# A change to a kernel

A Trainium2 kernel in Tile. Each change is traced through the code before it is run; then its result is given, and at the end why.

## The inputs

From the reference program:

~~~python
kernel_name = 'mk_conv_attn_hybrid_d4_conv_nchw256_e68af1'
~~~

The reference program's inputs, by name, type and shape:

~~~text
x: float32 [4, 256, 32, 32]
L0_conv_norm_g: float32 [256]
L0_conv_norm_b: float32 [256]
L0_conv_in_w: float32 [772, 256]
L0_conv_conv_w: float32 [512, 4]
L0_conv_conv_b: float32 [512]
L0_conv_dt_bias: float32 [4]
L0_conv_A_log: float32 [4]
L0_conv_Dp: float32 [4]
L0_conv_rms_w: float32 [256]
L0_conv_out_w: float32 [256, 256]
L0_conv_se1_w: float32 [64, 256]
L0_conv_se1_b: float32 [64]
L0_conv_se2_w: float32 [256, 64]
L0_conv_se2_b: float32 [256]
L1_conv_g_w: float32 [1, 256]
L1_conv_g_b: float32 [1]
L1_conv_theta_w: float32 [1, 256]
L1_conv_theta_b: float32 [1]
L1_conv_phi_w: float32 [1, 256]
L1_conv_phi_b: float32 [1]
L1_conv_w_w: float32 [256, 1]
L1_conv_w_b: float32 [256]
L1_conv_bn_gamma: float32 [256]
L1_conv_bn_beta: float32 [256]
L2_attn_Wq: float32 [256, 256]
L2_attn_bq: float32 [256]
L2_attn_Wk: float32 [256, 256]
L2_attn_bk: float32 [256]
L2_attn_Wv: float32 [256, 256]
L2_attn_bv: float32 [256]
L2_ffn_Wg: float32 [256, 8]
L2_ffn_bg: float32 [8]
L2_ffn_W1: float32 [8, 256, 1024]
L2_ffn_b1: float32 [8, 1024]
L2_ffn_W2: float32 [8, 1024, 256]
L2_ffn_b2: float32 [8, 256]
L3_attn_W_qk: float32 [2, 256, 256]
L3_attn_b_qk: float32 [2, 256]
L3_attn_W_v: float32 [256, 256]
L3_attn_b_v: float32 [256]
L3_attn_gamma: float32 [256]
L3_attn_beta: float32 [256]
L3_ffn_U_i: float32 [256, 256]
L3_ffn_V_i: float32 [256, 256]
L3_ffn_b_i: float32 [256]
L3_ffn_U_f: float32 [256, 256]
L3_ffn_V_f: float32 [256, 256]
L3_ffn_b_f: float32 [256]
L3_ffn_U_c: float32 [256, 256]
L3_ffn_V_c: float32 [256, 256]
L3_ffn_b_c: float32 [256]
L3_ffn_U_o: float32 [256, 256]
L3_ffn_V_o: float32 [256, 256]
L3_ffn_b_o: float32 [256]
~~~

## The kernel

This version passes the check below. Parts that the changes do not touch are left out, as marked.

~~~python
from contextlib import ExitStack
from types import SimpleNamespace
import concourse.bass as bass
import concourse.tile as tile
from concourse import mybir
from concourse._compat import with_exitstack
from concourse.masks import make_identity, make_lower_triangular, make_upper_triangular
F32 = mybir.dt.float32
AF = mybir.ActivationFunctionType
ALU = mybir.AluOpType
AX = mybir.AxisListType
PSUM = bass.MemoryType.PSUM
P = 128
B = 4
L = 1024
T = B * L
D = 256
C = D // P
W = 512
NBLK = T // W
BPI = L // W
NT = T // P
TPI = L // P
TPB = W // P
EPS = 1e-5
NH = 4
HD = 64
NXBC = 4
DCONV = 4
NSE = 64
E = 8
HID = 1024
NHC = HID // P
NG = 3
NJ = 4
COLS = {
    "norm_g": 2, "norm_b": 2, "conv_w": 16, "conv_b": 4, "rms_w": 2, "se1_b": 1, "se2_b": 2,
    "g_w": 2, "theta_w": 2, "phi_w": 2, "w_w": 2, "w_b": 2, "bn_gamma": 2, "bn_beta": 2,
    "bq": 2, "bk": 2, "b1": 64, "b_qk": 4, "gamma": 2, "beta": 2,
}
ROWS = {
# ... lines 42 to 44 left out
NCOL = sum(COLS.values())
NROW = sum(ROWS.values())
NW = {"w_l0": 260 + 512 + 256 + 64, "w_l2": 768 + 8, "w_l3": 768, "w_u": 768, "w_v": 768}
ZDT = D + NH
def _bc(ap, axis, n):
    a = ap.unsqueeze(axis)
    shape = list(a.shape)
    shape[axis] = n
    return a.to_broadcast(shape)
def _setup(s):
    nc = s.nc
    s.x = s.const.tile([P, C, B, L], F32, name="x")
# ... lines 57 to 59 left out
    s.xt = s.x.rearrange("p c b l -> p c (b l)")
    cols = s.const.tile([P, NCOL], F32, name="cols")
    nc.scalar.dma_start(cols, s.d["cols"])
    rows = s.const.tile([P, NROW], F32, name="rows")
    nc.scalar.dma_start(rows, s.d["rows"].to_broadcast([P, NROW]))
    s.col, s.row = {}, {}
    for held, sizes, src in ((s.col, COLS, cols), (s.row, ROWS, rows)):
        at = 0
# ... lines 68 to 70 left out
    s.ident = s.const.tile([P, P], F32, name="ident")
    make_identity(nc, s.ident)
    s.upper = s.const.tile([P, P], F32, name="upper")
    make_upper_triangular(nc, s.upper, diag=True)
    s.lower = s.const.tile([P, P], F32, name="lower")
    make_lower_triangular(nc, s.lower, diag=False)
    s.ones = s.const.tile([P, P], F32, name="ones")
    nc.vector.memset(s.ones, 1.0)
    s.avg = s.const.tile([P, P], F32, name="avg")
    nc.vector.memset(s.avg, 1.0 / D)
    s.avg_row = s.const.tile([P, 2 * NBLK - 1], F32, name="avg_row")
    nc.vector.memset(s.avg_row, 0.0)
    nc.vector.memset(s.avg_row[:, NBLK - 1 : NBLK], 1.0 / D)
    s.spread = s.const.tile([NBLK, NBLK, P], F32, name="spread")
    nc.vector.tensor_copy(s.spread, _bc(s.ident[:NBLK, :NBLK], 2, P))
    s.rank = s.const.tile([P, E], F32, name="rank")
    for e in range(E):
        nc.vector.memset(s.rank[:, e : e + 1], float(E - e))
    s.eps = s.const.tile([P, 1], F32, name="eps")
    nc.vector.memset(s.eps, EPS)
def _weights(s, name):
    w = s.wpool.tile([P, C, NW[name]], F32, name=name, tag="w")
    s.nc.scalar.dma_start(w, s.d[name].rearrange("(k p) n -> p k n", p=P))
    return w
def _layernorm(s, u, block=None):
    block = block or (lambda i: u[:, :, bass.ts(i, W)])
    nc = s.nc
    with ExitStack() as ctx:
        pool = ctx.enter_context(s.tc.tile_pool(name="ln", bufs=2))
        ps = ctx.enter_context(s.tc.tile_pool(name="ln_ps", bufs=2, space=PSUM))
        ps1 = ctx.enter_context(s.tc.tile_pool(name="ln_ps1", bufs=1, space=PSUM))
        var = ps1.tile([NBLK, W], F32, name="var")
        for i in range(NBLK):
            t = bass.ts(i, W)
            mean = ps.tile([P, W], F32, name="mean")
            for k in range(C):
                nc.tensor.matmul(mean, s.avg, s.xt[:, k, t], start=k == 0, stop=k == C - 1)
            nc.vector.tensor_sub(block(i), s.xt[:, :, t], _bc(mean, 1, C))
            sq = pool.tile([P, C, W], F32, name="sq")
            nc.scalar.activation(sq, block(i), AF.Square)
            for k in range(C):
                nc.tensor.matmul(
                    var,
                    s.avg_row[:, NBLK - 1 - i : 2 * NBLK - 1 - i],
                    sq[:, k, :],
                    start=i == 0 and k == 0,
                    stop=i == NBLK - 1 and k == C - 1,
                )
        std = pool.tile([NBLK, W], F32, name="std", bufs=1)
        nc.scalar.activation(std, var, AF.Sqrt, bias=s.eps[:NBLK])
        rstd = pool.tile([NBLK, W], F32, name="rstd", bufs=1)
        nc.vector.reciprocal(rstd, std)
        for i in range(NBLK):
            wide = ps.tile([P, W], F32, name="wide")
            nc.tensor.matmul(wide, s.spread[:, i, :], rstd, start=True, stop=True)
            nc.vector.tensor_mul(block(i), block(i), _bc(wide, 1, C))
def _layer0(s):
# ... lines 128 to 131 left out
    with ExitStack() as ctx:
        keep = ctx.enter_context(tc.tile_pool(name="l0_keep", bufs=1))
        se2 = keep.tile([NSE, D], F32, name="se2")
        nc.scalar.dma_start(se2, s.d["w_se2"])
        xbc = keep.tile([P, NXBC, B, DCONV - 1 + L], F32, name="xbc")
        nc.gpsimd.memset(xbc[:, :, :, : DCONV - 1], 0.0)
        zs = keep.tile([P, NT, D], F32, name="zs")
        dtr = keep.tile([P, NT, NH], F32, name="dtr")
        with ExitStack() as proj:
            upool = proj.enter_context(tc.tile_pool(name="l0_u", bufs=1))
            u = upool.tile([P, C, T], F32, name="u")
# ... lines 143 to 148 left out
            ps = proj.enter_context(tc.tile_pool(name="l0_ps", bufs=4, space=PSUM))
            for i in range(NBLK):
                b, t0 = divmod(i * W, L)
                for m in range(NXBC):
                    px = ps.tile([P, W], F32, name="px")
# ... lines 154 to 163 left out
                for n in range(i * TPB, (i + 1) * TPB):
                    pz = ps.tile([P, ZDT], F32, name="pz")
# ... lines 166 to 172 left out
        with tc.tile_pool(name="l0_conv", bufs=2) as pool:
            for b in range(B):
                for m in range(NXBC):
                    acc = pool.tile([P, L], F32, name="acc")
# ... lines 177 to 187 left out
        dt, decay, total, tail = _decays(s, keep, dtr)
        _scan(s, xbc, zs, dt, decay, total, tail)
        _out_and_se(s, zs, w_out, w_se1, se2)
def _decays(s, keep, dtr):
    nc, tc = s.nc, s.tc
    shape = [P, NT, NH]
    dt = keep.tile(shape, F32, name="dt")
    a = keep.tile(shape, F32, name="a")
    head = keep.tile(shape, F32, name="head")
    total = keep.tile(shape, F32, name="total")
    tail = keep.tile(shape, F32, name="tail")
    with ExitStack() as ctx:
        pool = ctx.enter_context(tc.tile_pool(name="dec", bufs=1))
        ps = ctx.enter_context(tc.tile_pool(name="dec_ps", bufs=3, space=PSUM))
        e = pool.tile(shape, F32, name="e")
        nc.vector.scalar_tensor_tensor(e, dtr, -1.0, dtr, ALU.mult, ALU.max)
        nc.scalar.activation(e, e, AF.Exp, scale=-1.0)
        e1 = pool.tile(shape, F32, name="e1")
        nc.vector.tensor_scalar_add(e1, e, 1.0)
        num = pool.tile(shape, F32, name="num")
        nc.scalar.activation(num, e1, AF.Ln)
        none = pool.tile(shape, F32, name="none")
        nc.vector.tensor_single_scalar(none, e1, 1.0, ALU.is_equal)
        nc.vector.tensor_add(num, num, none)
        den = pool.tile(shape, F32, name="den")
# ... lines 213 to 217 left out
        na = pool.tile([P, NH], F32, name="na")
        nc.scalar.activation(na, s.row["A_log"], AF.Exp)
        nc.vector.scalar_tensor_tensor(a, dt, -1.0, _bc(na, 1, NT), ALU.mult, ALU.mult)
        flat = a.rearrange("p n h -> p (n h)")
        for mat, dst in ((s.upper, head), (s.ones, total), (s.lower, tail)):
            p = ps.tile([P, NT * NH], F32, name="p")
# ... lines 224 to 227 left out
def _scan(s, xbc, zs, dt, decay, total, tail):
# ... lines 229 to 231 left out
    with ExitStack() as ctx:
        keep = ctx.enter_context(tc.tile_pool(name="ssm_state", bufs=1))
        pool = ctx.enter_context(tc.tile_pool(name="ssm", bufs=2))
        ps = ctx.enter_context(tc.tile_pool(name="ssm_ps", bufs=2, space=PSUM))
        states = [keep.tile([P, NH, HD], F32, name=f"state{b}") for b in range(B)]
        for c in range(TPI):
            t = slice(off + c * P, off + (c + 1) * P)
            for b in range(B):
# ... lines 240 to 242 left out
                ptr = ps.tile([P, 4, P], F32, name="ptr")
# ... lines 244 to 246 left out
                xb = pool.tile([P, 3, P], F32, name="xb")
                nc.scalar.copy(xb, ptr[:, :3, :])
                gm = pool.tile([P, P], F32, name="gm")
                nc.vector.tensor_mul(gm, ptr[:, 3, :], s.upper)
                xh = xb[:, :2, :].rearrange("p c (h d) -> p (c h) d", d=HD)
                au = pool.tile([P, NH, P], F32, name="au")
                nc.gpsimd.tensor_mul(au, _bc(s.upper, 1, NH), _bc(a[:, n, :], 2, P))
                pd = ps.tile([P, NH, P], F32, name="pd")
                nc.tensor.matmul(pd, s.lower, au, start=True, stop=True)
                m_h = pool.tile([P, NH, P], F32, name="m_h")
                nc.scalar.activation(m_h, pd, AF.Exp)
                nc.vector.tensor_mul(m_h, m_h, _bc(gm, 1, NH))
                xdt = pool.tile([P, NH, HD], F32, name="xdt")
                nc.gpsimd.tensor_mul(xdt, xh, _bc(dt[:, n, :], 2, HD))
                py = ps.tile([P, NH, HD], F32, name="py")
                for h in range(NH):
                    nc.tensor.matmul(py[:, h, :], m_h[:, h, :], xdt[:, h, :], start=True, stop=True)
                y = pool.tile([P, NH, HD], F32, name="y")
                nc.gpsimd.tensor_mul(y, xh, _bc(s.row["Dp"], 2, HD))
                nc.vector.tensor_add(y, y, py)
                xw = pool.tile([P, NH, HD], F32, name="xw")
                nc.gpsimd.tensor_mul(xw, xh, _bc(tail[:, n, :], 2, HD))
                pst = ps.tile([P, 2, NH, HD], F32, name="pst")
                if c > 0:
                    nc.tensor.matmul(pst[:, 0], cT, state, start=True, stop=True)
                    y_in = pool.tile([P, NH, HD], F32, name="y_in")
# ... lines 273 to 282 left out
def _out_and_se(s, y, w_out, w_se1, se2):
    nc, tc = s.nc, s.tc
    with ExitStack() as ctx:
        keep = ctx.enter_context(tc.tile_pool(name="out_keep", bufs=1))
        pool = ctx.enter_context(tc.tile_pool(name="out", bufs=2))
        ps = ctx.enter_context(tc.tile_pool(name="out_ps", bufs=2, space=PSUM))
        ss = keep.tile([P, NT], F32, name="ss")
        for n in range(NT):
            sq = pool.tile([P, D], F32, name="sq")
            nc.scalar.activation(sq, y[:, n, :], AF.Square, accum_out=ss[:, n : n + 1])
        rstd = keep.tile([P, NT], F32, name="rstd")
        nc.scalar.activation(rstd, ss, AF.Sqrt, bias=s.eps, scale=1.0 / D)
        nc.vector.reciprocal(rstd, rstd)
        o = keep.tile([P, C, T], F32, name="o")
        part = keep.tile([P, C, NBLK], F32, name="part")
        for i in range(NBLK):
            yT = pool.tile([P, C, W], F32, name="yT")
            for n in range(i * TPB, (i + 1) * TPB):
                nc.vector.tensor_scalar_mul(y[:, n, :], y[:, n, :], rstd[:, n : n + 1])
            for k in range(C):
                pt = ps.tile([P, TPB, P], F32, name="pt")
# ... lines 304 to 308 left out
            for m in range(C):
                po = ps.tile([P, W], F32, name="po")
# ... lines 311 to 317 left out
        pooled = keep.tile([P, C, B], F32, name="pooled")
# ... lines 319 to 322 left out
        p1 = ps.tile([NSE, B], F32, name="p1", bufs=1)
        for k in range(C):
            nc.tensor.matmul(p1, w_se1[:, k, :], pooled[:, k, :], start=k == 0, stop=k == C - 1)
        hdn = keep.tile([NSE, B], F32, name="hdn")
        nc.scalar.activation(hdn, p1, AF.Relu, bias=s.col["se1_b"][:NSE])
        for m in range(C):
            p2 = ps.tile([P, B], F32, name="p2", bufs=1)
            nc.tensor.matmul(p2, se2[:, bass.ts(m, P)], hdn, start=True, stop=True)
            att = pool.tile([P, B], F32, name="att")
# ... lines 332 to 337 left out
def _layer1(s):
    nc, tc = s.nc, s.tc
    with ExitStack() as ctx:
        keep = ctx.enter_context(tc.tile_pool(name="l1_keep", bufs=1))
        pool = ctx.enter_context(tc.tile_pool(name="l1", bufs=2))
        ps = ctx.enter_context(tc.tile_pool(name="l1_ps", bufs=2, space=PSUM))
        wide = {}
        for name in ("theta", "phi", "g"):
            wide[name] = keep.tile([P, C, P], F32, name=f"{name}_wide")
# ... lines 347 to 350 left out
        y = keep.tile([P, B, L], F32, name="y")
        dot = keep.tile([P, NBLK], F32, name="dot")
        for i in range(NBLK):
            b, t0 = divmod(i * W, L)
            p = {}
            for name in ("theta", "phi", "g"):
                p[name] = ps.tile([P, W], F32, name=f"p_{name}")
# ... lines 358 to 365 left out
            phi = pool.tile([P, W], F32, name="phi")
# ... lines 367 to 370 left out
        dots = keep.tile([P, B], F32, name="dots")
# ... lines 372 to 376 left out
        for c in range(C):
            wy = pool.tile([P, NBLK, W], F32, name="wy")
# ... lines 379 to 389 left out
def _batchnorm(s, pool, v, gamma):
    nc = s.nc
    n = v.shape[1]
    stats = pool.tile([P, n, nc.vector.BN_STATS_DIM], F32, name=f"bn_stats{n}")
    for i in range(n):
        nc.vector.bn_stats(stats[:, i, :], v[:, i, :])
    mv = pool.tile([P, 2], F32, name=f"bn_mv{n}")
    nc.vector.bn_aggr(mv, stats.rearrange("p n d -> p (n d)"))
    scale = pool.tile([P, 1], F32, name=f"bn_scale{n}")
# ... lines 399 to 402 left out
def _layer2_attention(s):
    nc, tc = s.nc, s.tc
    w = _weights(s, "w_l2")
    s.w_gate = w[:, :, 768:776]
    scale = D**-0.5
    with ExitStack() as ctx:
        keep = ctx.enter_context(tc.tile_pool(name="l2_keep", bufs=1))
        u = keep.tile([P, C, T], F32, name="u")
        _layernorm(s, u)
        pool = ctx.enter_context(tc.tile_pool(name="l2", bufs=2))
        small = ctx.enter_context(tc.tile_pool(name="l2_small", bufs=4))
        ps = ctx.enter_context(tc.tile_pool(name="l2_ps", bufs=2, space=PSUM))
        for b in range(B):
            qk = pool.tile([P, 2, C, L], F32, name="qk")
            for j, bias in enumerate(("bq", "bk")):
                for m in range(C):
                    for i in range(BPI):
                        p = ps.tile([P, W], F32, name="p_mm")
# ... lines 421 to 430 left out
            v = pool.tile([P, TPI, D], F32, name="v")
            for n in range(TPI):
                p = ps.tile([P, W], F32, name="p_mm")
# ... lines 434 to 439 left out
            for i in range(BPI):
                prT = pool.tile([P, TPI, W], F32, name="prT")
                for j in range(TPB):
                    q0 = i * W + j * P
                    p_s = ps.tile([P, BPI, W], F32, name="p_s")
# ... lines 445 to 450 left out
                    top = small.tile([P, 1], F32, name="top")
                    nc.vector.tensor_reduce(top, p_s, AX.XY, ALU.max)
                    nc.vector.tensor_scalar_mul(top, top, -scale)
                    pr = pool.tile([P, L], F32, name="pr")
                    total = small.tile([P, 1], F32, name="total")
# ... lines 456 to 461 left out
                    for g in range(TPI // TPB):
                        p_t = ps.tile([P, TPB, P], F32, name="p_t")
# ... lines 464 to 472 left out
                for m in range(C):
                    p = ps.tile([P, W], F32, name="p_mm")
# ... lines 475 to 481 left out
def _route(s, keep, u):
    nc, tc = s.nc, s.tc
    gate = keep.tile([P, NT, E], F32, name="gate")
    with ExitStack() as ctx:
        pool = ctx.enter_context(tc.tile_pool(name="route", bufs=1))
        ps = ctx.enter_context(tc.tile_pool(name="route_ps", bufs=1, space=PSUM))
        pl = ps.tile([P, NT, E], F32, name="pl")
        for n in range(NT):
            for k in range(C):
                nc.tensor.matmul(
                    pl[:, n, :], u[:, k, bass.ts(n, P)], s.w_gate[:, k, :],
                    start=k == 0, stop=k == C - 1,
                )
        lg = pool.tile([P, NT, E], F32, name="lg")
        nc.vector.tensor_add(lg, pl, _bc(s.row["bg"], 1, NT))
        tops, picks = [], []
        for i in range(2):
            top = pool.tile([P, NT], F32, name=f"top{i}")
            nc.vector.tensor_reduce(top, lg, AX.X, ALU.max)
            pick = pool.tile([P, NT, E], F32, name=f"pick{i}")
            nc.vector.tensor_tensor(pick, lg, _bc(top, 2, E), ALU.is_equal)
            nc.vector.tensor_mul(pick, pick, _bc(s.rank, 1, NT))
            first = pool.tile([P, NT], F32, name=f"first{i}")
            nc.vector.tensor_reduce(first, pick, AX.X, ALU.max)
            nc.vector.tensor_tensor(pick, pick, _bc(first, 2, E), ALU.is_equal)
            if i == 0:
                nc.vector.scalar_tensor_tensor(lg, pick, -3.0e38, lg, ALU.mult, ALU.add)
            tops.append(top)
            picks.append(pick)
        second = pool.tile([P, NT], F32, name="second")
        nc.vector.tensor_sub(second, tops[1], tops[0])
        nc.scalar.activation(second, second, AF.Exp)
        first = pool.tile([P, NT], F32, name="first")
        nc.vector.tensor_scalar_add(first, second, 1.0)
        nc.vector.reciprocal(first, first)
        nc.vector.tensor_mul(second, second, first)
        nc.vector.tensor_mul(gate, picks[0], _bc(first, 2, E))
        nc.vector.tensor_mul(picks[1], picks[1], _bc(second, 2, E))
        nc.vector.tensor_add(gate, gate, picks[1])
    return gate
def _layer2_experts(s):
    nc, tc = s.nc, s.tc
    with ExitStack() as ctx:
        keep = ctx.enter_context(tc.tile_pool(name="moe_keep", bufs=1))
        wp = ctx.enter_context(tc.tile_pool(name="moe_w", bufs=2))
        b2 = keep.tile([E, D], F32, name="b2")
        nc.scalar.dma_start(b2, s.d["b2"])
        def load(e):
            w1 = wp.tile([P, C, HID], F32, name="w1")
            nc.sync.dma_start(w1, s.d["w1"][e].rearrange("(k p) n -> p k n", p=P))
            w2 = wp.tile([P, NHC, D], F32, name="w2")
            nc.sync.dma_start(w2, s.d["w2"][e].rearrange("(k p) n -> p k n", p=P))
            return w1, w2
        held = load(0)
        u = keep.tile([P, C, T], F32, name="u")
        acc = keep.tile([P, NT, D], F32, name="acc")
        _layernorm(s, u)
        gate = _route(s, keep, u)
        with ExitStack() as body:
            hp = body.enter_context(tc.tile_pool(name="moe_h", bufs=2))
            ps = body.enter_context(tc.tile_pool(name="moe_ps", bufs=4, space=PSUM))
            for e in range(E):
                w1, w2 = held
                if e + 1 < E:
                    held = load(e + 1)
                for i in range(NBLK):
                    hT = hp.tile([P, NHC, W], F32, name="hT")
                    for m in range(NHC):
                        ph = ps.tile([P, W], F32, name="ph")
                        for k in range(C):
                            nc.tensor.matmul(
                                ph, w1[:, k, bass.ts(m, P)], u[:, k, bass.ts(i, W)],
                                start=k == 0, stop=k == C - 1,
                            )
                        nc.scalar.activation(
                            hT[:, m, :], ph, AF.Gelu,
                            bias=s.col["b1"][:, e * NHC + m : e * NHC + m + 1],
                        )
                    for j in range(TPB):
                        n = i * TPB + j
                        po = ps.tile([P, D], F32, name="po")
                        for m in range(NHC):
                            nc.tensor.matmul(
                                po, hT[:, m, bass.ts(j, P)], w2[:, m, :],
                                start=m == 0, stop=m == NHC - 1,
                            )
                        g = gate[:, n, e : e + 1]
                        if e == 0:
                            nc.vector.tensor_scalar_mul(acc[:, n, :], po, g)
                        else:
                            nc.vector.scalar_tensor_tensor(
                                acc[:, n, :], po, g, acc[:, n, :], ALU.mult, ALU.add
                            )
        with ExitStack() as tail:
            pool = tail.enter_context(tc.tile_pool(name="moe_t", bufs=2))
            ps = tail.enter_context(tc.tile_pool(name="moe_t_ps", bufs=2, space=PSUM))
            for i in range(NBLK):
                pg = ps.tile([E, TPB, P], F32, name="pg")
                for j in range(TPB):
                    nc.tensor.transpose(pg[:, j, :], gate[:, i * TPB + j, :], s.ident)
                gT = pool.tile([E, W], F32, name="gT")
                nc.scalar.copy(gT, pg.rearrange("e j q -> e (j q)"))
                for m in range(C):
                    p = ps.tile([P, W], F32, name="p")
                    nc.tensor.matmul(p, b2[:, bass.ts(m, P)], gT, start=True, stop=False)
                    for j in range(TPB):
                        nc.tensor.matmul(
                            p[:, bass.ts(j, P)], acc[:, i * TPB + j, bass.ts(m, P)], s.ident,
                            start=False, stop=j == TPB - 1,
                        )
                    xs = s.xt[:, m, bass.ts(i, W)]
                    nc.vector.tensor_add(xs, xs, p)
def _layer3_attention(s):
    nc, tc = s.nc, s.tc
    w = _weights(s, "w_l3")
    with ExitStack() as ctx:
        keep = ctx.enter_context(tc.tile_pool(name="l3_keep", bufs=1))
        u = keep.tile([P, C, T], F32, name="u")
        _layernorm(s, u)
        q = keep.tile([P, C, T], F32, name="q")
        lam = keep.tile([P, C, B, D], F32, name="lam")
        with ExitStack() as body:
            pool = body.enter_context(tc.tile_pool(name="l3", bufs=2))
            ps = body.enter_context(tc.tile_pool(name="l3_ps", bufs=2, space=PSUM))
            ps1 = body.enter_context(tc.tile_pool(name="l3_ps1", bufs=1, space=PSUM))
            for b in range(B):
                key = pool.tile([P, C, L], F32, name="key")
                for j in range(2):
                    for m in range(C):
                        for i in range(BPI):
                            t = slice(b * L + i * W, b * L + (i + 1) * W)
                            p = ps.tile([P, W], F32, name="p_mm")
# ... lines 614 to 622 left out
                top = pool.tile([P, C], F32, name="top")
                nc.vector.tensor_reduce(top, key, AX.X, ALU.max, negate=True)
                total = pool.tile([P, C], F32, name="total")
# ... lines 626 to 633 left out
                pl = [ps1.tile([P, D], F32, name=f"p_lam{m}") for m in range(C)]
                for n in range(TPI):
                    p_k = ps.tile([P, C, P], F32, name="p_k")
                    for m in range(C):
                        nc.tensor.transpose(p_k[:, m, :], key[:, m, bass.ts(n, P)], s.ident)
                    kt = pool.tile([P, C, P], F32, name="kt")
                    nc.scalar.copy(kt, p_k)
                    p_v = ps.tile([P, D], F32, name="p_v")
# ... lines 642 to 646 left out
                    v = pool.tile([P, D], F32, name="v")
# ... lines 648 to 652 left out
        pool = ctx.enter_context(tc.tile_pool(name="l3_bn", bufs=2))
        ps = ctx.enter_context(tc.tile_pool(name="l3_bn_ps", bufs=4, space=PSUM))
# ... lines 655 to 658 left out
            nc.vector.tensor_scalar_add(v, v, s.col["beta"][:, m : m + 1])
        for b in range(B):
            for i in range(BPI):
                t = slice(b * L + i * W, b * L + (i + 1) * W)
                for m in range(C):
                    p = ps.tile([P, W], F32, name="p_o")
# ... lines 665 to 670 left out
def _layer3_lstm(s):
# ... lines 672 to 674 left out
    S = C * B
    Q = NG * C * 32
    SB = P // B
    with ExitStack() as ctx:
        keep = ctx.enter_context(tc.tile_pool(name="lstm_keep", bufs=1))
        xg = keep.tile([P, L // SB, NJ * Q], F32, name="xg")
        bias = s.row["b_lstm"]
# ... lines 682 to 685 left out
        with ExitStack() as proj:
            upool = proj.enter_context(tc.tile_pool(name="lstm_u", bufs=1))
            u = upool.tile([P, C, T], F32, name="u")
            ub = u.rearrange("p c (l b) -> p c b l", b=B)
            _layernorm(s, u, lambda i: ub[:, :, i // BPI, i % BPI * W : (i % BPI + 1) * W])
            ps = proj.enter_context(tc.tile_pool(name="lstm_u_ps", bufs=4, space=PSUM))
            for i in range(L // SB):
                for n in range(2):
                    cols = slice(n * 2 * Q, (n + 1) * 2 * Q)
                    p = ps.tile([P, 2 * Q], F32, name="p")
# ... lines 696 to 701 left out
        hp = ctx.enter_context(tc.tile_pool(name="lstm_h", bufs=1))
        pool = ctx.enter_context(tc.tile_pool(name="lstm", bufs=3))
        ps = ctx.enter_context(tc.tile_pool(name="lstm_ps", bufs=1, space=PSUM))
        hs = hp.tile([P, L, S], F32, name="hs")
        parts = [slice(0, 2 * C * 32), slice(2 * C * 32, Q)]
        pre = [
            [ps.tile([P, v.stop - v.start], F32, name=f"pre{i}{n}") for n, v in enumerate(parts)]
            for i in range(2)
        ]
        tri = [hp.tile([P, 52], F32, name=f"tri{i}") for i in range(2)]
# ... lines 712 to 717 left out
        def inject(t):
            i, r = divmod(t, SB)
            for p, v in zip(pre[t % 2], parts):
                for j in range(NJ):
                    nc.tensor.matmul(
                        p[32 * j : 32 * j + B, :], s.ident[:, r * B : (r + 1) * B],
                        xg[:, i, j * Q + v.start : j * Q + v.stop], start=True, stop=t == 0,
                    )
        inject(0)
        for t in range(L):
# ... lines 728 to 739 left out
            col = pool.tile([P, 2 * C, 32], F32, name="col")
# ... lines 741 to 747 left out
            row = pool.tile([P, C * 32], F32, name="row")
            nc.scalar.activation(row, pre[t % 2][1], AF.Tanh)
            scan = pool.tile([P, 3 * S], F32, name="scan")
# ... lines 751 to 754 left out
            tc_ = pool.tile([P, S], F32, name="tc_")
            nc.scalar.activation(tc_, cell, AF.Tanh)
            gate = pool.tile([P, C, 32], F32, name="gate")
# ... lines 758 to 773 left out
def _store(s):
    for b in range(B):
        for c in range(C):
            s.nc.sync.dma_start(s.out[b, c * P : (c + 1) * P, :], s.x[:, c, b, :])
PHASES = [
# ... lines 779 to 782 left out
def conv_attn_hybrid_kernel(ctx: ExitStack, tc: tile.TileContext, d: dict, out: bass.AP):
    s = SimpleNamespace(tc=tc, nc=tc.nc, d=d, out=out)
    s.const = ctx.enter_context(tc.tile_pool(name="const", bufs=1))
    s.wpool = ctx.enter_context(tc.tile_pool(name="weights", bufs=2))
    for phase in PHASES:
        phase(s)
def _layout(inputs):
    import numpy as np
    i = {k: np.asarray(v) for k, v in inputs.items()}
    l0, l1, l2 = (
        {k[len(p) :]: v for k, v in i.items() if k.startswith(p)}
        for p in ("L0_conv_", "L1_conv_", "L2_attn_")
    )
    moe, l3, lstm = (
        {k[len(p) :]: v for k, v in i.items() if k.startswith(p)}
        for p in ("L2_ffn_", "L3_attn_", "L3_ffn_")
    )
    def chunks(v):
        return v.reshape(-1, P).T
    def gates(name):
        v = np.stack([lstm[f"{name}_{g}"].reshape(-1, C, NJ, 32) for g in ("c", "i", "o")])
        return v.transpose(1, 3, 0, 2, 4).reshape(v.shape[1], -1)
    se1_b = np.zeros((P, 1), l0["se1_b"].dtype)
    se1_b[:NSE, 0] = l0["se1_b"]
    cols = {
# ... lines 808 to 811 left out
        "bq": chunks(l2["bq"]), "bk": chunks(l2["bk"]), "b1": chunks(moe["b1"]),
        **{k: chunks(l3[k]) for k in ("b_qk", "gamma", "beta")},
    }
    rows = {
        **{k: l0[k] for k in ("dt_bias", "A_log", "Dp")},
        **{k: l1[k] for k in ("g_b", "theta_b", "phi_b")},
        "bv": l2["bv"], "bg": moe["bg"], "b_v": l3["b_v"],
        "b_lstm": gates("b")[0],
    }
    in_w = l0["in_w"].T
    arrays = {
# ... lines 823 to 830 left out
        "w1": moe["W1"], "w2": moe["W2"], "b2": moe["b2"],
# ... lines 832 to 836 left out
def kernel(**inputs):
# ... lines 838 to 841 left out
    for name, a in _layout(inputs).items():
        arrays[f"in_{name}_dram"] = a
        d[name] = nc.dram_tensor(
            f"in_{name}_dram", a.shape, mybir.dt.from_np(a.dtype), kind="ExternalInput"
        ).ap()
    out = nc.dram_tensor("out_0_dram", (B, D, L), F32, kind="ExternalOutput").ap()
# ... lines 848 to 852 left out
~~~

## The check

Each version is built for the chip and then run in the instruction-level simulator with its race detector on. The run must end, and the outputs must be finite and agree with the reference within bounds. A version can fail by a data race, a semaphore race, a deadlock, NaN or inf, wrong values, a read of memory that it has not written, or a refusal by the build. The simulator fills memory that was never written with NaN and refuses most reads of bytes that still belong to an earlier tile. Tile gives a tile its slot at its first write; tiles of one tag take their slots in the order in which the code first writes them, while other ready work may be reordered; a deadlock over slots is found when the kernel is built.

## Change 1, to the kernel above

~~~diff
--- before.py
+++ after.py
@@ -6,10 +6,12 @@
 from concourse._compat import with_exitstack
 from concourse.masks import make_identity, make_lower_triangular, make_upper_triangular
 F32 = mybir.dt.float32
+I32 = mybir.dt.int32
 AF = mybir.ActivationFunctionType
 ALU = mybir.AluOpType
 AX = mybir.AxisListType
 PSUM = bass.MemoryType.PSUM
+DRAM = bass.MemoryType.DRAM
 P = 128
 B = 4
 L = 1024
@@ -31,12 +33,18 @@
 E = 8
 HID = 1024
 NHC = HID // P
+TW = 256
+TILES = (2 * T + E * (TW - 1)) // TW
+ROW = D + E + 1
+NMOE = C * HID + NHC * D + NHC + D
+FILL = 2
+ROUTES = 2
 NG = 3
 NJ = 4
 COLS = {
     "norm_g": 2, "norm_b": 2, "conv_w": 16, "conv_b": 4, "rms_w": 2, "se1_b": 1, "se2_b": 2,
     "g_w": 2, "theta_w": 2, "phi_w": 2, "w_w": 2, "w_b": 2, "bn_gamma": 2, "bn_beta": 2,
-    "bq": 2, "bk": 2, "b1": 64, "b_qk": 4, "gamma": 2, "beta": 2,
+    "bq": 2, "bk": 2, "b_qk": 4, "gamma": 2, "beta": 2,
 }
 ROWS = {
     "dt_bias": 4, "A_log": 4, "Dp": 4, "g_b": 1, "theta_b": 1, "phi_b": 1,
@@ -88,6 +96,18 @@
         nc.vector.memset(s.rank[:, e : e + 1], float(E - e))
     s.eps = s.const.tile([P, 1], F32, name="eps")
     nc.vector.memset(s.eps, EPS)
+    dram = s.dram
+    s.order = dram.tile([E * T, ROW], F32, name="order")
+    s.acc = dram.tile([T + TW, D], F32, name="acc")
+    zero = s.const.tile([P, FILL * ROW], F32, name="zero")
+    nc.gpsimd.memset(zero, 0.0)
+    for i in range(E * T // (P * FILL)):
+        nc.sync.dma_start(
+            s.order[i * P * FILL : (i + 1) * P * FILL, :].rearrange("(p f) r -> p (f r)", p=P), zero
+        )
+    nc.sync.dma_start(
+        s.acc[T:, :].rearrange("(p f) r -> p (f r)", p=P), zero[:, : TW // P * D]
+    )
 def _weights(s, name):
     w = s.wpool.tile([P, C, NW[name]], F32, name=name, tag="w")
     s.nc.scalar.dma_start(w, s.d[name].rearrange("(k p) n -> p k n", p=P))
@@ -479,118 +499,286 @@
                         )
                     xs = s.x[:, m, b, bass.ts(i, W)]
                     nc.vector.tensor_add(xs, xs, p)
-def _route(s, keep, u):
-    nc, tc = s.nc, s.tc
-    gate = keep.tile([P, NT, E], F32, name="gate")
-    with ExitStack() as ctx:
-        pool = ctx.enter_context(tc.tile_pool(name="route", bufs=1))
-        ps = ctx.enter_context(tc.tile_pool(name="route_ps", bufs=1, space=PSUM))
-        pl = ps.tile([P, NT, E], F32, name="pl")
-        for n in range(NT):
-            for k in range(C):
-                nc.tensor.matmul(
-                    pl[:, n, :], u[:, k, bass.ts(n, P)], s.w_gate[:, k, :],
-                    start=k == 0, stop=k == C - 1,
-                )
-        lg = pool.tile([P, NT, E], F32, name="lg")
-        nc.vector.tensor_add(lg, pl, _bc(s.row["bg"], 1, NT))
-        tops, picks = [], []
-        for i in range(2):
-            top = pool.tile([P, NT], F32, name=f"top{i}")
-            nc.vector.tensor_reduce(top, lg, AX.X, ALU.max)
-            pick = pool.tile([P, NT, E], F32, name=f"pick{i}")
-            nc.vector.tensor_tensor(pick, lg, _bc(top, 2, E), ALU.is_equal)
-            nc.vector.tensor_mul(pick, pick, _bc(s.rank, 1, NT))
-            first = pool.tile([P, NT], F32, name=f"first{i}")
-            nc.vector.tensor_reduce(first, pick, AX.X, ALU.max)
-            nc.vector.tensor_tensor(pick, pick, _bc(first, 2, E), ALU.is_equal)
-            if i == 0:
-                nc.vector.scalar_tensor_tensor(lg, pick, -3.0e38, lg, ALU.mult, ALU.add)
-            tops.append(top)
-            picks.append(pick)
-        second = pool.tile([P, NT], F32, name="second")
-        nc.vector.tensor_sub(second, tops[1], tops[0])
-        nc.scalar.activation(second, second, AF.Exp)
-        first = pool.tile([P, NT], F32, name="first")
-        nc.vector.tensor_scalar_add(first, second, 1.0)
-        nc.vector.reciprocal(first, first)
-        nc.vector.tensor_mul(second, second, first)
-        nc.vector.tensor_mul(gate, picks[0], _bc(first, 2, E))
-        nc.vector.tensor_mul(picks[1], picks[1], _bc(second, 2, E))
-        nc.vector.tensor_add(gate, gate, picks[1])
-    return gate
 def _layer2_experts(s):
     nc, tc = s.nc, s.tc
     with ExitStack() as ctx:
+        order, acc = s.order, s.acc
         keep = ctx.enter_context(tc.tile_pool(name="moe_keep", bufs=1))
-        wp = ctx.enter_context(tc.tile_pool(name="moe_w", bufs=2))
-        b2 = keep.tile([E, D], F32, name="b2")
-        nc.scalar.dma_start(b2, s.d["b2"])
-        def load(e):
-            w1 = wp.tile([P, C, HID], F32, name="w1")
-            nc.sync.dma_start(w1, s.d["w1"][e].rearrange("(k p) n -> p k n", p=P))
-            w2 = wp.tile([P, NHC, D], F32, name="w2")
-            nc.sync.dma_start(w2, s.d["w2"][e].rearrange("(k p) n -> p k n", p=P))
-            return w1, w2
-        held = load(0)
-        u = keep.tile([P, C, T], F32, name="u")
-        acc = keep.tile([P, NT, D], F32, name="acc")
-        _layernorm(s, u)
-        gate = _route(s, keep, u)
-        with ExitStack() as body:
-            hp = body.enter_context(tc.tile_pool(name="moe_h", bufs=2))
-            ps = body.enter_context(tc.tile_pool(name="moe_ps", bufs=4, space=PSUM))
-            for e in range(E):
-                w1, w2 = held
-                if e + 1 < E:
-                    held = load(e + 1)
-                for i in range(NBLK):
-                    hT = hp.tile([P, NHC, W], F32, name="hT")
-                    for m in range(NHC):
-                        ph = ps.tile([P, W], F32, name="ph")
-                        for k in range(C):
-                            nc.tensor.matmul(
-                                ph, w1[:, k, bass.ts(m, P)], u[:, k, bass.ts(i, W)],
-                                start=k == 0, stop=k == C - 1,
-                            )
-                        nc.scalar.activation(
-                            hT[:, m, :], ph, AF.Gelu,
-                            bias=s.col["b1"][:, e * NHC + m : e * NHC + m + 1],
-                        )
-                    for j in range(TPB):
-                        n = i * TPB + j
-                        po = ps.tile([P, D], F32, name="po")
-                        for m in range(NHC):
-                            nc.tensor.matmul(
-                                po, hT[:, m, bass.ts(j, P)], w2[:, m, :],
-                                start=m == 0, stop=m == NHC - 1,
-                            )
-                        g = gate[:, n, e : e + 1]
-                        if e == 0:
-                            nc.vector.tensor_scalar_mul(acc[:, n, :], po, g)
-                        else:
-                            nc.vector.scalar_tensor_tensor(
-                                acc[:, n, :], po, g, acc[:, n, :], ALU.mult, ALU.add
-                            )
+        plan = _dispatch(s, keep, order, acc)
+        _expert_tiles(s, order, acc, plan)
         with ExitStack() as tail:
             pool = tail.enter_context(tc.tile_pool(name="moe_t", bufs=2))
-            ps = tail.enter_context(tc.tile_pool(name="moe_t_ps", bufs=2, space=PSUM))
+            ps = tail.enter_context(tc.tile_pool(name="moe_t_ps", bufs=4, space=PSUM))
             for i in range(NBLK):
-                pg = ps.tile([E, TPB, P], F32, name="pg")
-                for j in range(TPB):
-                    nc.tensor.transpose(pg[:, j, :], gate[:, i * TPB + j, :], s.ident)
-                gT = pool.tile([E, W], F32, name="gT")
-                nc.scalar.copy(gT, pg.rearrange("e j q -> e (j q)"))
+                rows = pool.tile([P, TPB, D], F32, name="rows")
+                nc.sync.dma_start(
+                    rows, acc[i * W : (i + 1) * W, :].rearrange("(j p) d -> p j d", p=P)
+                )
                 for m in range(C):
                     p = ps.tile([P, W], F32, name="p")
-                    nc.tensor.matmul(p, b2[:, bass.ts(m, P)], gT, start=True, stop=False)
                     for j in range(TPB):
-                        nc.tensor.matmul(
-                            p[:, bass.ts(j, P)], acc[:, i * TPB + j, bass.ts(m, P)], s.ident,
-                            start=False, stop=j == TPB - 1,
+                        nc.tensor.transpose(
+                            p[:, bass.ts(j, P)], rows[:, j, bass.ts(m, P)], s.ident
                         )
-                    xs = s.xt[:, m, bass.ts(i, W)]
-                    nc.vector.tensor_add(xs, xs, p)
+                    dst = s.xt[:, m, bass.ts(i, W)]
+                    if m % 2:
+                        nc.vector.tensor_copy(dst, p)
+                    else:
+                        nc.scalar.copy(dst, p)
+def _dispatch(s, keep, order, acc):
+    nc, tc = s.nc, s.tc
+    GT = NT // ROUTES
+    with ExitStack() as ctx:
+        const = ctx.enter_context(tc.tile_pool(name="disp_const", bufs=1))
+        pool = ctx.enter_context(tc.tile_pool(name="disp", bufs=2))
+        one = ctx.enter_context(tc.tile_pool(name="disp_one", bufs=1))
+        ps = ctx.enter_context(tc.tile_pool(name="disp_ps", bufs=4, space=PSUM))
+        ps1 = ctx.enter_context(tc.tile_pool(name="disp_ps1", bufs=1, space=PSUM))
+        wide = const.tile([P, C, D + E], F32, name="wide")
+        nc.vector.memset(wide, 0.0)
+        for k in range(C):
+            nc.vector.tensor_copy(wide[:, k, bass.ts(k, P)], s.ident)
+        p_w = ps1.tile([P, E], F32, name="p_w")
+        for k in range(C):
+            nc.tensor.matmul(p_w, s.avg, s.w_gate[:, k, :], start=k == 0, stop=k == C - 1)
+        nc.vector.tensor_sub(wide[:, :, D:], s.w_gate, _bc(p_w, 1, C))
+        token = const.tile([P, NT, 1], F32, name="token")
+        nc.gpsimd.iota(
+            token, pattern=[[P, NT], [1, 1]], base=0, channel_multiplier=1,
+            allow_small_or_imprecise_dtypes=True,
+        )
+        start = const.tile([P, E], F32, name="start")
+        nc.gpsimd.iota(
+            start, pattern=[[T, E]], base=-1, channel_multiplier=0,
+            allow_small_or_imprecise_dtypes=True,
+        )
+        onward = const.tile([P, E, GT], F32, name="onward")
+        nc.vector.memset(onward, 1.0)
+        nc.vector.memset(onward[:, :, 0:1], 0.0)
+        carry = start
+        for g in range(ROUTES):
+            raw = pool.tile([P, GT, D + E], F32, name="raw")
+            row = pool.tile([P, GT, ROW], F32, name="row")
+            mv = pool.tile([P, GT, 2], F32, name="mv")
+            for j in range(GT):
+                n = g * GT + j
+                p = ps.tile([P, D + E], F32, name="p")
+                for k in range(C):
+                    nc.tensor.matmul(
+                        p, s.xt[:, k, bass.ts(n, P)], wide[:, k, :], start=k == 0, stop=k == C - 1
+                    )
+                nc.scalar.copy(raw[:, j, :], p)
+                nc.sync.dma_start(acc[bass.ts(n, P), :], raw[:, j, :D])
+                stats = pool.tile([P, nc.vector.BN_STATS_DIM], F32, name="stats", bufs=4)
+                nc.vector.bn_stats(stats, raw[:, j, :D])
+                nc.vector.bn_aggr(mv[:, j, :], stats)
+            rstd = pool.tile([P, GT], F32, name="rstd")
+            nc.scalar.activation(rstd, mv[:, :, 1], AF.Sqrt, bias=s.eps)
+            nc.vector.reciprocal(rstd, rstd)
+            lg = pool.tile([P, GT, E], F32, name="lg")
+            nc.vector.tensor_mul(lg, raw[:, :, D:], _bc(rstd, 2, E))
+            nc.vector.tensor_add(lg, lg, _bc(s.row["bg"], 1, GT))
+            picks = _choose(s, one, lg, row[:, :, D : D + E])
+            both = pool.tile([P, GT, E], F32, name="both")
+            nc.vector.tensor_add(both, picks[0], picks[1])
+            flat = both.rearrange("p n e -> p (n e)")
+            p_c = ps1.tile([P, 2, GT, E], F32, name="p_c")
+            for i, mat in enumerate((s.upper, s.ones)):
+                nc.tensor.matmul(
+                    p_c[:, i].rearrange("p n e -> p (n e)"), mat, flat, start=True, stop=True
+                )
+            total = pool.tile([P, E, GT], F32, name="total")
+            nc.vector.tensor_copy(total, p_c[:, 1].rearrange("p n e -> p e n"))
+            upto = pool.tile([P, E, GT], F32, name="upto")
+            nc.vector.tensor_copy(upto, total)
+            nc.vector.tensor_add(upto[:, :, 0], upto[:, :, 0], carry)
+            incl = pool.tile([P, E, GT], F32, name="incl")
+            nc.vector.tensor_tensor_scan(
+                incl.rearrange("p e n -> p (e n)"), onward.rearrange("p e n -> p (e n)"),
+                upto.rearrange("p e n -> p (e n)"), 0.0, ALU.mult, ALU.add,
+            )
+            nc.vector.tensor_sub(total, incl, total)
+            place = pool.tile([P, GT, E], F32, name="place")
+            nc.vector.tensor_add(place, p_c[:, 0], total.rearrange("p e n -> p n e"))
+            carry = keep.tile([P, E], F32, name=f"carry{g}")
+            nc.vector.tensor_copy(carry, incl[:, :, GT - 1])
+            at = pool.tile([P, 2, GT], I32, name="at")
+            for i in range(2):
+                mine = pool.tile([P, GT, E], F32, name="mine")
+                nc.vector.tensor_mul(mine, picks[i], place)
+                where = pool.tile([P, GT], F32, name="where")
+                nc.vector.tensor_reduce(where, mine, AX.X, ALU.add)
+                nc.vector.tensor_copy(at[:, i, :], where)
+            nc.vector.tensor_copy(row[:, :, D + E : D + E + 1], token[:, bass.ts(g, GT), :])
+            for j in range(GT):
+                nc.vector.tensor_scalar(
+                    row[:, j, :D], raw[:, j, :D], mv[:, j, 0:1], rstd[:, j : j + 1],
+                    ALU.subtract, ALU.mult,
+                )
+                for i in range(2):
+                    nc.gpsimd.indirect_dma_start(
+                        out=order, out_offset=bass.IndirectOffsetOnAxis(at[:, i, j : j + 1], 0),
+                        in_=row[:, j, :], in_offset=None,
+                    )
+        return _plan(s, keep, one, start, carry)
+def _choose(s, pool, lg, gate):
+    nc = s.nc
+    n = lg.shape[1]
+    tops, picks = [], []
+    for i in range(2):
+        top = pool.tile([P, n], F32, name=f"top{i}")
+        nc.vector.tensor_reduce(top, lg, AX.X, ALU.max)
+        pick = pool.tile([P, n, E], F32, name=f"pick{i}")
+        nc.vector.tensor_tensor(pick, lg, _bc(top, 2, E), ALU.is_equal)
+        nc.vector.tensor_mul(pick, pick, _bc(s.rank, 1, n))
+        first = pool.tile([P, n], F32, name=f"first{i}")
+        nc.vector.tensor_reduce(first, pick, AX.X, ALU.max)
+        nc.vector.tensor_tensor(pick, pick, _bc(first, 2, E), ALU.is_equal)
+        if i == 0:
+            nc.vector.scalar_tensor_tensor(lg, pick, -3.0e38, lg, ALU.mult, ALU.add)
+        tops.append(top)
+        picks.append(pick)
+    second = pool.tile([P, n], F32, name="second")
+    nc.vector.tensor_sub(second, tops[1], tops[0])
+    nc.scalar.activation(second, second, AF.Exp)
+    first = pool.tile([P, n], F32, name="first")
+    nc.vector.tensor_scalar_add(first, second, 1.0)
+    nc.vector.reciprocal(first, first)
+    nc.vector.tensor_mul(second, second, first)
+    other = pool.tile([P, n, E], F32, name="other")
+    nc.vector.tensor_mul(gate, picks[0], _bc(first, 2, E))
+    nc.vector.tensor_mul(other, picks[1], _bc(second, 2, E))
+    nc.vector.tensor_add(gate, gate, other)
+    return picks
+def _plan(s, keep, pool, start, carry):
+    nc = s.nc
+    SUB = TW // P
+    const = {}
+    for name, shape, pattern, base, by_part in (
+        ("e", [P, 1, E], [[1, E]], 0, 0),
+        ("tile", [P, TILES, 1], [[1, TILES]], 0, 0),
+        ("edge", [P, 1, T // TW], [[TW, T // TW]], 0, 0),
+        ("slot", [P, 1, SUB], [[P, SUB]], 0, 1),
+    ):
+        const[name] = pool.tile(shape, F32, name=f"c_{name}")
+        nc.gpsimd.iota(
+            const[name].rearrange("p a b -> p (a b)"), pattern=pattern, base=base,
+            channel_multiplier=by_part, allow_small_or_imprecise_dtypes=True,
+        )
+    def new(name, *shape, dtype=F32, pool=pool):
+        return pool.tile([P, *shape], dtype, name=name)
+    count = new("count", E)
+    nc.vector.tensor_sub(count, carry, start)
+    over = new("over", E, T // TW)
+    nc.vector.tensor_tensor(
+        over, _bc(count, 2, T // TW), const["edge"].to_broadcast([P, E, T // TW]), ALU.is_gt
+    )
+    tiles = new("tiles", E)
+    nc.vector.tensor_reduce(tiles, over, AX.X, ALU.add)
+    end = new("end", E)
+    nc.vector.tensor_tensor_scan(end, s.ones[:, :E], tiles, 0.0, ALU.mult, ALU.add)
+    begin = new("begin", E)
+    nc.vector.tensor_sub(begin, end, tiles)
+    by_tile = const["tile"].to_broadcast([P, TILES, E])
+    past = new("past", TILES, E)
+    nc.vector.tensor_tensor(past, _bc(end, 1, TILES), by_tile, ALU.is_le)
+    expert = new("expert", TILES)
+    nc.vector.tensor_reduce(expert, past, AX.X, ALU.add)
+    nc.vector.tensor_scalar_min(expert, expert, float(E - 1))
+    own = new("own", TILES, E, pool=keep)
+    nc.vector.tensor_tensor(
+        own, const["e"].to_broadcast([P, TILES, E]), _bc(expert, 2, E), ALU.is_equal
+    )
+    def of_expert(name, v):
+        mine = new(f"{name}_mine", TILES, E)
+        nc.vector.tensor_mul(mine, own, _bc(v, 1, TILES))
+        out = new(name, TILES)
+        nc.vector.tensor_reduce(out, mine, AX.X, ALU.add)
+        return out
+    nth = of_expert("first_tile", begin)
+    nc.vector.tensor_sub(nth, const["tile"].rearrange("p t o -> p (t o)"), nth)
+    left = of_expert("left", count)
+    nc.vector.scalar_tensor_tensor(left, nth, -float(TW), left, ALU.mult, ALU.add)
+    nc.vector.tensor_scalar_min(nth, nth, float(T // TW - 1))
+    row0 = new("row0", TILES)
+    nc.vector.scalar_tensor_tensor(row0, expert, float(T // TW), nth, ALU.mult, ALU.add)
+    shape = [P, TILES, SUB]
+    slot = const["slot"].to_broadcast(shape)
+    rows = new("rows", TILES, SUB, dtype=I32, pool=keep)
+    nc.vector.scalar_tensor_tensor(rows, _bc(row0, 2, SUB), float(TW), slot, ALU.mult, ALU.add)
+    weights = new("weights", TILES, dtype=I32, pool=keep)
+    nc.vector.scalar_tensor_tensor(
+        weights, expert, float(P), const["slot"][:, :, 0].to_broadcast([P, TILES]),
+        ALU.mult, ALU.add,
+    )
+    holds = new("holds", TILES, SUB, pool=keep)
+    nc.vector.tensor_tensor(holds, slot, _bc(left, 2, SUB), ALU.is_lt)
+    spare = new("spare", TILES, SUB, pool=keep)
+    nc.vector.tensor_scalar(spare, slot, float(T), None, ALU.add)
+    gone = new("gone", TILES, SUB)
+    nc.vector.tensor_mul(gone, spare, holds)
+    nc.vector.tensor_sub(spare, spare, gone)
+    return SimpleNamespace(rows=rows, weights=weights, own=own, holds=holds, spare=spare)
+def _expert_tiles(s, order, acc, plan):
+    nc, tc = s.nc, s.tc
+    SUB = TW // P
+    with ExitStack() as ctx:
+        wp = ctx.enter_context(tc.tile_pool(name="moe_w", bufs=3))
+        pool = ctx.enter_context(tc.tile_pool(name="moe", bufs=2))
+        ps = ctx.enter_context(tc.tile_pool(name="moe_ps", bufs=2, space=PSUM))
+        for i in range(TILES):
+            wt = wp.tile([P, NMOE], F32, name="wt")
+            nc.gpsimd.indirect_dma_start(
+                out=wt, out_offset=None, in_=s.d["moe"],
+                in_offset=bass.IndirectOffsetOnAxis(plan.weights[:, i : i + 1], 0),
+            )
+            w1 = wt[:, : C * HID].rearrange("p (k n) -> p k n", k=C)
+            w2 = wt[:, C * HID : C * HID + NHC * D].rearrange("p (k n) -> p k n", k=NHC)
+            b1 = wt[:, NMOE - D - NHC : NMOE - D]
+            b2 = wt[:, NMOE - D :]
+            rows, xT = [], pool.tile([P, C, TW], F32, name="xT")
+            p_x = ps.tile([P, C, TW], F32, name="p_x", bufs=1)
+            for j in range(SUB):
+                r = pool.tile([P, ROW], F32, name=f"r{j}", bufs=3)
+                nc.gpsimd.indirect_dma_start(
+                    out=r, out_offset=None, in_=order,
+                    in_offset=bass.IndirectOffsetOnAxis(plan.rows[:, i, j : j + 1], 0),
+                )
+                for k in range(C):
+                    nc.tensor.transpose(p_x[:, k, bass.ts(j, P)], r[:, bass.ts(k, P)], s.ident)
+                rows.append(r)
+            nc.vector.tensor_copy(xT, p_x)
+            hT = pool.tile([P, NHC, TW], F32, name="hT")
+            for m in range(NHC):
+                ph = ps.tile([P, TW], F32, name="ph", bufs=3)
+                for k in range(C):
+                    nc.tensor.matmul(
+                        ph, w1[:, k, bass.ts(m, P)], xT[:, k, :], start=k == 0, stop=k == C - 1
+                    )
+                nc.scalar.activation(hT[:, m, :], ph, AF.Gelu, bias=b1[:, m : m + 1])
+            for j in range(SUB):
+                r = rows[j]
+                to = pool.tile([P, 1], I32, name="to", bufs=4)
+                at = pool.tile([P, 1], F32, name="at", bufs=4)
+                nc.vector.tensor_mul(at, r[:, D + E : D + E + 1], plan.holds[:, i, j : j + 1])
+                nc.vector.tensor_add(to, at, plan.spare[:, i, j : j + 1])
+                part = pool.tile([P, E], F32, name="part", bufs=4)
+                nc.vector.tensor_mul(part, r[:, D : D + E], plan.own[:, i, :])
+                g = pool.tile([P, 1], F32, name="g", bufs=4)
+                nc.vector.tensor_reduce(g, part, AX.X, ALU.add)
+                po = ps.tile([P, D], F32, name="po", bufs=2)
+                for m in range(NHC):
+                    nc.tensor.matmul(
+                        po, hT[:, m, bass.ts(j, P)], w2[:, m, :],
+                        start=m == 0, stop=m == NHC - 1,
+                    )
+                y = pool.tile([P, D], F32, name="y", bufs=4)
+                nc.vector.tensor_add(y, po, b2)
+                nc.vector.tensor_scalar_mul(y, y, g)
+                nc.gpsimd.indirect_dma_start(
+                    out=acc, out_offset=bass.IndirectOffsetOnAxis(to, 0),
+                    in_=y, in_offset=None, compute_op=ALU.add,
+                )
 def _layer3_attention(s):
     nc, tc = s.nc, s.tc
     w = _weights(s, "w_l3")
@@ -783,6 +971,7 @@
 def conv_attn_hybrid_kernel(ctx: ExitStack, tc: tile.TileContext, d: dict, out: bass.AP):
     s = SimpleNamespace(tc=tc, nc=tc.nc, d=d, out=out)
     s.const = ctx.enter_context(tc.tile_pool(name="const", bufs=1))
+    s.dram = ctx.enter_context(tc.tile_pool(name="dram", bufs=1, space=DRAM))
     s.wpool = ctx.enter_context(tc.tile_pool(name="weights", bufs=2))
     for phase in PHASES:
         phase(s)
@@ -809,7 +998,7 @@
         "conv_w": l0["conv_w"].reshape(NXBC, P, DCONV).transpose(1, 0, 2).reshape(P, -1),
         "se1_b": se1_b,
         **{k: chunks(l1[k]) for k in ("g_w", "theta_w", "phi_w", "w_w", "w_b", "bn_gamma", "bn_beta")},
-        "bq": chunks(l2["bq"]), "bk": chunks(l2["bk"]), "b1": chunks(moe["b1"]),
+        "bq": chunks(l2["bq"]), "bk": chunks(l2["bk"]),
         **{k: chunks(l3[k]) for k in ("b_qk", "gamma", "beta")},
     }
     rows = {
@@ -828,7 +1017,15 @@
         ),
         "w_se2": l0["se2_w"].T,
         "w_l2": np.concatenate([l2["Wq"].T, l2["Wk"].T, l2["Wv"].T, moe["Wg"]], 1),
-        "w1": moe["W1"], "w2": moe["W2"], "b2": moe["b2"],
+        "moe": np.concatenate(
+            [
+                moe["W1"].reshape(E, C, P, HID).transpose(0, 2, 1, 3).reshape(E * P, -1),
+                moe["W2"].reshape(E, NHC, P, D).transpose(0, 2, 1, 3).reshape(E * P, -1),
+                moe["b1"].reshape(E, NHC, P).transpose(0, 2, 1).reshape(E * P, -1),
+                np.repeat(moe["b2"], P, axis=0),
+            ],
+            1,
+        ),
         "w_l3": np.concatenate([l3["W_qk"][0], l3["W_qk"][1], l3["W_v"]], 1),
         "w_u": gates("U"),
         "w_v": gates("V"),
~~~

### Trace

**Step 1. The hunks in order.**
- Constants: I32, DRAM, TW=256, TILES, ROW=265, NMOE=4360, FILL=2, ROUTES=2. `b1` leaves COLS.
- `_setup`: DRAM tiles `order` [32768, 265] and `acc` [4352, 256], an SBUF `zero` [P, 530], and fills on the sync queue.
- `_route` is removed. `_layer2_experts` becomes `_dispatch`, `_expert_tiles`, and a tail that overwrites `s.xt`.
- `_dispatch`, `_choose`, `_plan`: routing, positions, indirect scatters into `order`, and index tables in `keep`.
- `_expert_tiles`: gathers of weights and rows, two matmul layers, indirect accumulate into `acc`.
- Pool `dram`; `_layout` drops `b1`, `w1`, `w2`, `b2` and adds `moe`.

**Step 2. Does the new `zero` tile still fit beside layer 0?** Bytes per partition, padded to 32:
- const: x 32768, cols 55·4→224, rows 5216 (1303 values, from the names and shapes used), five matrices 2560, avg_row 64, spread 4096, rank 32, eps 32, zero 2120→2144. Total 47136.
- Weights: 2·1092·4=8736, two slots, 17472. Running total 64608.
- l0_keep: 1024+65728+32768+512 plus five of 512 = 102592, giving 167200. u 32768 gives 199968. The `ln` pool, 8192+2048+2048, gives 212256.

The Trainium skill (SBUF) gives 224 KiB active less 16 KiB scratch, about 208 KiB. The printed tiles fit with about 600 bytes left. Part of `_layer0` is left out and no verdict rests on it. The LSTM's printed peak is 64608+98304+32768+12288=207968, also inside.

**Step 3. Are `order` and `acc` wholly written before being read?** The fill loop runs 32768/256=128 trips. Trip 0 covers rows 0..255, trip 64 rows 16384..16639, trip 127 rows 32512..32767. Each view is [128, 530], matching `zero`. `s.acc[T:]` is 256 rows, [128, 512], from `zero[:, :512]`. Rows 0..4095 come from `acc[bass.ts(n, P), :]`, n=0..31. Every byte has a writer.

**Step 4. Does `wide` give the right rows and logits?** Chunk k has the identity in columns k·128.., so columns 0..255 of `p` are x transposed. The last eight hold Wg minus its column mean: `p_w` sums `s.avg` (1/256) over both chunks. x·(Wg−mean Wg) equals (x−mean x)·Wg, and rstd is multiplied in afterwards. `bn_aggr` supplies mean and variance over 256 values, as the old layernorm did. `wide[:, :, D:]` has one PSUM input, which is legal. The algebra agrees; only rounding differs, which could matter at a near tie.

**Step 5. Are the positions right?** `start` is e·4096−1. `s.upper` with its diagonal as lhsT gives an inclusive count over partitions; `s.ones` gives the total per 128 tokens. The scan resets where `onward` is 0 and adds `carry` at n=0. Subtracting `total` makes it exclusive. The first token of expert 3 lands at 12287+0+1=12288=3·4096. For g=1, `carry0` holds 12287+count, so positions continue. The largest value is 32767, exact in fp32 and as int32. The two choices differ by expert, and one scatter uses one choice of 128 tokens, so its rows are unique.

**Step 6. Single-slot pools and lifetimes.** `picks` of g=0 sit in bufs=1 slots; their last reads are `tensor_mul(mine, picks[i], place)`, before g=1 writes `pick0`. `p_c` has one bank, read by `total` and `place` before g=1's matmul. `raw` and `row` have two slots for two trips. No slot waits on a later trip. PSUM is 4+1+1 banks here, 1+3+2 in the expert pass, 4 in the tail.

**Step 7. Does TILES cover every split?** (8192+2040)//256=39, and sum of floor((c+255)/256) over eight experts is at most 39. With counts of 1024 each, `tiles`=4 and `end`=4, 8, .., 32. Tile 0 has expert 0, row0=0. Tile 17 has expert 4, nth=1, row0=65, rows 16640..16895. Tile 38 has `past`=8 clamped to 7, nth=38−28=10, left=1024−2560<0, so `holds`=0. `left` uses nth before its clamp to 15. The largest row is 127·256+255=32767, in bounds.

**Step 8. Do unheld rows spoil anything?** With `holds`=0, `to`=0+T+slot, between 4096 and 4351, inside `acc`. With `holds`=1, `spare`−`gone`=0, so `to` is the token. Unheld rows hold zeros or real expert-7 data, all finite, and go to rows no later read touches. Within one DMA, held tokens of one expert are distinct and spare slots distinct, so the skill's rule on repeated scatter indices is met.

**Step 9. Are successive accumulates ordered?** A token's two experts lie in different tiles, so two DMAs may read-modify-write the same row. The Trainium skill (DMA) warns that an accumulate landing between another's read and write is lost, and that one queue does not order them. Every accumulate names `out=acc`, the whole pool tile, as does every scatter `out=order` and gather `in_=order`. Tile tracks write-after-write and read-after-write on its tiles and emits the semaphores, so each waits for the previous one. The sync writes in `_dispatch` precede in the same tracking, and the tail's `acc[i * W : ...]` reads follow it. The accumulate is issued from GpSimd, the engine the skill requires.

**Step 10. Weights and gates.** `moe` row e·128+p is W1 [C, HID], W2 [NHC, D], b1 [NHC], b2. The widths 2048+2048+8+256 make 4360, and the slices of `wt` match. `weights`=expert·128+p, at most 1023. `r` holds both gates; `own` selects this expert's. y=(po+b2)·g equals the old gated sum including b2.

**Step 11. PSUM and operands.** Four transposes fill `p_x`, [2, 256] fp32, one bank, disjoint columns, nothing accumulating. GpSimd touches only SBUF and DRAM in the added lines: memset, iota, indirect DMAs. VectorE takes at most one PSUM tensor each time, and all operands start at partition 0.

**Step 12. Tail.** `acc` began as x and received both experts' sums, so copying into `dst` replaces the old `tensor_add(xs, xs, p)`. The transposes give feature m·128+p against token i·512+j·128+q, as before.

**Step 13. Forecast.** No fault was followed to a failure. Left-over risks are the margin of about 600 bytes in step 2 and a near tie in step 4. The riskiest access is the repeated indirect accumulate into `acc`, closed by `out=acc` being one tracked tile. A pass is expected.

Verdict before the run: it passes the check (chance of passing: 76 in 100).

### Result

The version passed the check. It also gave the right result on a Trainium2 chip.

## Why change 1 passed

A near version read memory that it had not written, or went out of bounds:

~~~text
RuntimeError: Attempt to read data for sbuf tensor row_3705 (id: 516) accessed memory that's potentially conflicting with
  - qk_3047 (line 423, id: 455)
~~~

From that version to this one:

~~~diff
--- before.py
+++ after.py
@@ -36,6 +36,7 @@
 TW = 256
 TILES = (2 * T + E * (TW - 1)) // TW
-ROW = 272
+ROW = D + E + 1
 NMOE = C * HID + NHC * D + NHC + D
+FILL = 2
 ROUTES = 2
 NG = 3
@@ -96,4 +97,16 @@
     s.eps = s.const.tile([P, 1], F32, name="eps")
     nc.vector.memset(s.eps, EPS)
+    dram = s.dram
+    s.order = dram.tile([E * T, ROW], F32, name="order")
+    s.acc = dram.tile([T + TW, D], F32, name="acc")
+    zero = s.const.tile([P, FILL * ROW], F32, name="zero")
+    nc.gpsimd.memset(zero, 0.0)
+    for i in range(E * T // (P * FILL)):
+        nc.sync.dma_start(
+            s.order[i * P * FILL : (i + 1) * P * FILL, :].rearrange("(p f) r -> p (f r)", p=P), zero
+        )
+    nc.sync.dma_start(
+        s.acc[T:, :].rearrange("(p f) r -> p (f r)", p=P), zero[:, : TW // P * D]
+    )
 def _weights(s, name):
     w = s.wpool.tile([P, C, NW[name]], F32, name=name, tag="w")
@@ -490,7 +503,5 @@
     nc, tc = s.nc, s.tc
     with ExitStack() as ctx:
-        dram = ctx.enter_context(tc.tile_pool(name="moe_dram", bufs=1, space=DRAM))
-        order = dram.tile([E * T, ROW], F32, name="order")
-        acc = dram.tile([T + TW, D], F32, name="acc")
+        order, acc = s.order, s.acc
         keep = ctx.enter_context(tc.tile_pool(name="moe_keep", bufs=1))
         plan = _dispatch(s, keep, order, acc)
@@ -961,4 +972,5 @@
     s = SimpleNamespace(tc=tc, nc=tc.nc, d=d, out=out)
     s.const = ctx.enter_context(tc.tile_pool(name="const", bufs=1))
+    s.dram = ctx.enter_context(tc.tile_pool(name="dram", bufs=1, space=DRAM))
     s.wpool = ctx.enter_context(tc.tile_pool(name="weights", bufs=2))
     for phase in PHASES:
~~~

The place that decides is the scatter's source. `indirect_dma_start` reads `in_=row[:, j, :]`, all `ROW` columns. The writers of `row` are `row[:, j, :D]` (columns 0 to 255), the gates through `row[:, :, D : D + E]` (256 to 263) and the token in `row[:, :, D + E : D + E + 1]` (264). That is 265 columns, and `ROW = D + E + 1` is 265, so nothing unwritten is read.

The near version had `ROW = 272`. With the same writers, columns 265 to 271 of each of the 16 rows per trip have none. The message names a read of `row_3705` whose bytes may still be those of `qk_3047`, an attention tile, which fits. The message does not name the instruction, but the only other read of `row`, `nc.vector.tensor_add(gate, gate, other)` in `_choose`, stays in columns 256 to 263, which are already written, so the reader was this scatter. The rule that bytes of an earlier tile may not be read comes from the message and the stated check.

The near version also lacked the fills. `order` rows that no token claims, and `acc[T:]`, which the accumulate reads before it adds, would then have no writer; the run stopped before that, so this is not run. Here the 128 writes of `zero` and the write to `s.acc[T:, :]` cover them.

The trace in hindsight. The forecast was right, though the trace never set the columns written into `row` against the scatter's width. Step 3 did the matching work for `order` and `acc`, and its 128 trips of 256 rows recount correctly.

Step 8 is false in "go to rows no later read touches": the accumulating DMA reads its destination, so later tiles' accumulates read rows 4096 to 4351 again. The `s.acc[T:, :]` fill keeps that finite.

Step 2's sum (212256, about 600 left) recounts, but rests on a partly left-out layer; the build's success settles that space sufficed. The passing values settle step 4's near-tie doubt for these inputs. Step 9 rests on Tile's dependency tracking, and the race-free run and the chip result agree with it.

To carry over. When a change scatters or gathers whole padded rows, compare the row width constant with the columns actually written into the SBUF tile, and check that DRAM rows read by gathers or accumulating DMAs are filled first.
